# A change to a kernel

A Trainium2 kernel in raw Bass. Each change is traced through the code before it is run; then its result is given, and at the end why.

## The inputs

From the reference program:

~~~python
kernel_name = 'mk_adaln_d1_jaxref_r8_cb290e'
_drawn_inputs = setup_inputs
def setup_inputs(seed: int=0):
    np.random.seed(seed)
    _w = jnp.asarray
    def _L0_attn_setup():
        import jax, jax.numpy as jnp
        import numpy as np
        B, T, DM = (1, 1024, 128)
        DS, DC, EXP = (16, 4, 2)
        DI = DM * EXP
        key = jax.random.key(seed)
        ks = jax.random.split(key, 6)
        sc = lambda k, shape, s: jax.random.normal(k, shape, jnp.float32) * s
        return {'x': jax.random.normal(ks[0], (B, T, DM), jnp.float32), 'W_in': sc(ks[1], (DM, 2 * DI), 0.02), 'conv_w': sc(ks[2], (DI, 1, DC), 0.2), 'conv_b': jnp.zeros((DI,), jnp.float32), 'W_x': sc(ks[3], (DI, 2 * DS + 1), 0.02), 'A_log': jnp.log(jnp.arange(1, DS + 1, dtype=jnp.float32)), 'D': jnp.ones((DI,), jnp.float32), 'W_out': sc(ks[4], (DI, DM), 0.02)}
    _L0_attn_in = _L0_attn_setup()
    def _L0_ffn_setup():
        import jax, jax.numpy as jnp
        import numpy as np
        B, S, D = (4, 256, 128)
        E = 8
        TOPK = 2
        I = 938
        def _swiglu(x, gate_up, down):
            h = jnp.einsum('bsd,fd->bsf', x, gate_up)
            g, u = jnp.split(h, 2, axis=-1)
            return jnp.einsum('bsi,di->bsd', jax.nn.silu(g) * u, down)
        key = jax.random.key(seed)
        ks = jax.random.split(key, 6)
        scale = 1.0 / np.sqrt(D)
        return {'hidden_states': jax.random.normal(ks[0], (B, S, D), dtype=jnp.float32), 'gate_weight': jax.random.normal(ks[1], (E, D), dtype=jnp.float32) * scale, 'shared_gate_up': jax.random.normal(ks[2], (2 * I, D), dtype=jnp.float32) * scale, 'shared_down': jax.random.normal(ks[3], (D, I), dtype=jnp.float32) * (1.0 / np.sqrt(I)), 'experts_gate_up': jax.random.normal(ks[4], (E, 2 * I, D), dtype=jnp.float32) * scale, 'experts_down': jax.random.normal(ks[5], (E, D, I), dtype=jnp.float32) * (1.0 / np.sqrt(I))}
    _L0_ffn_in = _L0_ffn_setup()
    _L0_c = _w((lambda *s: np.random.randn(*s).astype(np.float32) * 0.05)(16, 128))
    _L0_wmod = _w((lambda *s: np.random.randn(*s).astype(np.float32) * 0.05)(128, 6 * 128) * 128 ** (-0.5))
    _d = {'L0_attn_x': _L0_attn_in['x'], 'L0_attn_W_in': _L0_attn_in['W_in'], 'L0_attn_conv_w': _L0_attn_in['conv_w'], 'L0_attn_conv_b': _L0_attn_in['conv_b'], 'L0_attn_W_x': _L0_attn_in['W_x'], 'L0_attn_A_log': _L0_attn_in['A_log'], 'L0_attn_D': _L0_attn_in['D'], 'L0_attn_W_out': _L0_attn_in['W_out'], 'L0_ffn_gate_weight': _L0_ffn_in['gate_weight'], 'L0_ffn_shared_gate_up': _L0_ffn_in['shared_gate_up'], 'L0_ffn_shared_down': _L0_ffn_in['shared_down'], 'L0_ffn_experts_gate_up': _L0_ffn_in['experts_gate_up'], 'L0_ffn_experts_down': _L0_ffn_in['experts_down'], 'L0_c': _L0_c, 'L0_wmod': _L0_wmod}
    _x0 = _d['L0_attn_x']
    _d['L0_attn_x'] = jax.random.normal(jax.random.fold_in(jax.random.key(seed), 1), (16, 256, 128), dtype=_x0.dtype)
    del _x0
    return _d
def setup_inputs(seed=0):
    import zlib
    import numpy as np
    out = dict(_drawn_inputs(seed))
    spreads = {'L0_attn_conv_b': (0.0, 0.1), 'L0_attn_D': (1.0, 0.2)}
    factors = {}
    for name, (base, spread) in spreads.items():
        noise = np.random.default_rng([zlib.crc32(name.encode()), seed]).standard_normal(out[name].shape)
        drawn = base * np.exp(spread * noise) if base else spread * noise
        out[name] = jnp.asarray(drawn.astype(out[name].dtype))
    for name, factor in factors.items():
        out[name] = (out[name] * factor).astype(out[name].dtype)
    return out
~~~

## The kernel

This version passes the check below. Parts that the changes do not touch are left out, as marked.

~~~python
from contextlib import ExitStack
import numpy as np
import concourse.bass as bass
from concourse import mybir
F32 = mybir.dt.float32
F32R = mybir.dt.float32r
I32 = mybir.dt.int32
U32 = mybir.dt.uint32
ALU = mybir.AluOpType
ACT = mybir.ActivationFunctionType
AX = mybir.AxisListType
P = 128
SEQS = 16
SEQ = 256
TOKENS = SEQS * SEQ
CH = TOKENS // P
G = 8
GC = CH // G
GS = SEQS // G
GT = GC * P
DI = 2 * P
NS = 16
XD = 2 * NS + 1
TAPS = 4
# ... lines 25 to 27 left out
E = 8
FF = 938
FC = 8
FL = FF - (FC - 1) * P
WC = 3 * FC * P
TILE = 512
TR = TILE // P
REGION = TOKENS + TILE
ROW = P + 2
# ... lines 37 to 39 left out
CONST = ("ident", "below7", "above7", "lvl6", "lvl5", "lvl4", "later16", "upto16", "before", "ones")
def constants():
# ... lines 42 to 47 left out
    mats = [u == t, u > t, u <= t, span(64), span(32), span(16), same & (u > t), same & (u >= t), u < t, u >= 0]
# ... lines 49 to 53 left out
    for want in (1, 0):
        cols = [np.full((P, 1), par == want) for par in (0, 1)]
        for half in LEVELS[1:]:
            for b in range(P // (2 * half)):
                cols.append((u // (2 * half) == b) & ((u // half) % 2 == want))
        roles.append(np.concatenate(cols, 1))
    expert = np.arange(E)[None, :] + 0 * u
    seg = np.tile(np.arange(GC) > 0, E)[None, :] & (u >= 0)
    many = np.arange(E)[None, :] * TILE + 0 * u
    small = np.concatenate([upto, equal, block, *roles, seg, E - expert, expert * REGION, many], 1)
    big = np.concatenate([np.broadcast_to(m, (P, P)) for m in mats], 1)
    token = (np.arange(CH)[None, :, None] * P + np.arange(P)[:, None, None]) * 2 + np.arange(2)[None, None, :]
    return (np.ascontiguousarray(big, np.float32), np.ascontiguousarray(small, np.float32),
            np.ascontiguousarray(token, np.float32))
SMALL = {}
_at = 0
for _name, _n in (("upto", BLK), ("equal", BLK), ("block", NB), ("upper", 9), ("lower", 9), ("seg", E * GC),
                  ("rev", E), ("region", E), ("many", E)):
# ... lines 72 to 78 stand in the diff
        def sb(name, shape, dt=F32):
            return ctx.enter_context(nc.sbuf_tensor(name, shape, dt))
        def sem(name):
            return ctx.enter_context(nc.semaphore(name))
        mods_dram = nc.dram_tensor("mods_dram", (SEQS, 4, P), F32, kind="Internal").ap()
        sorted_dram = nc.dram_tensor("sorted_dram", (E * REGION, ROW), F32, kind="Internal").ap()
        result_dram = nc.dram_tensor("result_dram", (2 * TOKENS, P), F32, kind="Internal").ap()
        mats = sb("mats", [P, len(CONST), P])
        M = {n: mats[:, i, :] for i, n in enumerate(CONST)}
        small = sb("small", [P, NSMALL])
        S = {n: small[:, o:o + k] for n, (o, k) in SMALL.items()}
        token2 = sb("token2", [P, CH, 2])
        w_in = sb("w_in", [P, 4, P])
        w_out = sb("w_out", [P, 2, P])
        w_x = sb("w_x", [P, 2, XD])
        cols = sb("cols", [P, 2, TAPS + 2])
        a_log = sb("a_log", [P, NS])
        a_neg = sb("a_neg", [P, NS])
# ... lines 97 to 100 left out
        sc_t = sb("sc_t", [P, SEQS])
        shift_a = sb("shift_a", [P, SEQS])
        scale_a = sb("scale_a", [P, SEQS])
# ... lines 104 to 109 left out
        X = sb("X", [P, CH, P])
# ... lines 111 to 159 left out
        plan = sb("plan", [P, 3, E], I32)
        cmp = sb("cmp", [P, E, E])
        pad = sb("pad", [P, TR, ROW])
        xh = sb("xh", [P, TILE], F32R)
        xl = sb("xl", [P, TILE], F32R)
        stage = sb("stage", [P, WC])
        w_hi = [sb(f"w_hi{i}", [P, WC], F32R) for i in range(2)]
        w_lo = [sb(f"w_lo{i}", [P, WC], F32R) for i in range(2)]
        sg = sb("sg", [P, 3, TILE])
        prod = sb("prod", [P, 3, TILE])
        ah = sb("ah", [P, 3, TILE], F32R)
        al = sb("al", [P, 3, TILE], F32R)
        y_sb = sb("y_sb", [P, TILE])
        gated = sb("gated", [P, TILE])
# ... lines 174 to 178 left out
        fin = [stage[:, k * GC * 2 * P:(k + 1) * GC * 2 * P] for k in range(3)]
        fin += [v[:].rearrange("p h t -> p (h t)") for v in (acc, xsT, sz, xs_tok, yT)]
        fin = [v.rearrange("p (j k d) -> p j k d", j=GC, k=2) for v in fin]
        PS = ctx.enter_context(nc.psum_tensor("PS", [P, 8, 512], F32))
        NARROW = {"gate": (5,), "up": (6,), "down": 7, "turn": 5}
        WIDE = {"gate": (0, 1, 2), "up": (3, 4, 5), "down": 6, "turn": 7}
        X_BANK = (0, 1, 1, 0)
        COUNTS = PS[:, 1, 0:2 * E]
        LAST_COUNTS = PS[:, 7, 0:2 * E]
        def bank(kind, where, c=0):
            b = where[kind]
# ... lines 190 to 196 stand in the diff
            cg_done levels_in pairs_in levels_exp pairs_exp pq_ready pqT_done pqT_ready cg_used pairs_ready
            m_done mT_ready mo_ready y_done y_ready o_done var_b eps_b rstd_b shift_b nx_b h2_ready h2_both h2T_done
            xh_ready xl_ready logits_done lg_ready soft_in soft_out picked_ready counts_done counts_read
            rows_ready sorted_out dve_chain raw_in split_hi split_done  piece_hi piece_done gate_done up_done silu_done prod_done
            ah_ready al_ready al_late down_done y_bank_done y_sb_ready yt_done y_out gated_free tile_in xt_done rh_ready
            rl_ready aux_read aux_moved results_out plan_ready pads_out final_added final_gated final_sum final_ready_dve final_ready_pool
            out_done gb_in""".split()
        names += [f"final_in{g}" for g in range(G)]
        s = {n: sem("s_" + n) for n in names}
        block = ctx.enter_context(nc.Block())
# ... lines 207 to 212 stand in the diff
        def tile_count(engine, e):
            return engine.value_load(plan[0:1, 0, bass.ds(e, 1)], min_val=1, max_val=MAX_TILES)
        def tiles_of(engine, e):
            tiles = tile_count(engine, e)
            first = engine.value_load(plan[0:1, 1, bass.ds(e, 1)], min_val=0, max_val=MAX_FIRST)
            return tiles, first
        @block.sync
        def _(sp):
            def load_raw(x):
                gu = a["w_gu"][bass.ds(x, 1)].rearrange("o d f -> (o d) f")
                dn = a["w_dn"][bass.ds(x, 1)].rearrange("o f d -> (o f) d")
                last = FC - 1
                sp.dma_start(stage[:, 0:FF], gu[:, 0:FF]).then_inc(s["raw_in"], 16)
                sp.dma_start(stage[:, FC * P:FC * P + FF], gu[:, FF:2 * FF]).then_inc(s["raw_in"], 16)
                sp.dma_start(stage[:, 2 * FC * P:2 * FC * P + last * P].rearrange("p (c d) -> p c d", d=P),
                             dn[0:last * P, :].rearrange("(c p) d -> p c d", p=P)).then_inc(s["raw_in"], 16)
                sp.dma_start(stage[0:FL, 2 * FC * P + last * P:WC], dn[last * P:FF, :]).then_inc(s["raw_in"], 16)
            x_view = a["x"].rearrange("(c p) d -> p c d", p=P)
            def load_x(c0, n):
# ... lines 232 to 249 stand in the diff
            sp.dma_start(mods_dram, mod_rows[:]).then_inc(s["mods_out"], 16)
            sp.wait_ge(s["stage_clear"], 1)
            load_raw(0)
            sp.wait_ge(s["mods_out"], 16)
            def load_tab(g):
                sp.dma_start(tab[:], mods_dram[bass.ds(g * GS, GS), 0:3, :].unsqueeze(0).to_broadcast(
                    [P, GS, 3, P])).then_inc(s["tab_in"], 16)
            def load_tab_g(g):
                sp.dma_start(tab_g[:], mods_dram[bass.ds(g * GS, GS), 3, :].unsqueeze(0).to_broadcast(
# ... lines 259 to 261 left out
            sp.dma_start(gb_all[:], mods_dram[:, 3, :].unsqueeze(0).to_broadcast([P, SEQS, P])).then_inc(s["gb_in"], 16)
            sp.wait_ge(s["split_done"], 1)
            load_raw(1)
            with sp.Fori(1, G) as g:
                sp.wait_ge(s["tab_free"], g)
# ... lines 267 to 296 stand in the diff
            out_view = a["out"].rearrange("(c p) d -> p c d", p=P)
            for g in range(G):
                sp.dma_start(fin[g], res[:, g * GC:(g + 1) * GC]).then_inc(s[f"final_in{g}"], 16)
            for q in range(G // 2):
                sp.wait_ge(s["final_ready_dve"], q + 1)
                apart(sp)
                sp.wait_ge(s["final_ready_pool"], q + 1)
                sp.dma_start(out_view[:, q * 2 * GC:(q + 1) * 2 * GC, :], X[:, q * 2 * GC:(q + 1) * 2 * GC, :]).then_inc(
                    s["out_done"], 16)
            sp.wait_ge(s["tile_in"], 16 * (count + 1))
            apart(sp)
            sp.wait_ge(s["out_done"], 16 * G // 2)
        @block.gpsimd
        def _(pool):
            V = nc.gpsimd
            def split_hi(x, buf):
                pool.wait_ge(s["raw_in"], 16 * NRAW * (x + 1))
                apart(pool)
                V.tensor_tensor(w_hi[buf][:], stage[:], M["ones"][:, 0:1].to_broadcast([P, WC]), ALU.mult).then_inc(
                    s["split_hi"], 1)
            def split_lo(x, buf):
                pool.wait_ge(s["split_hi"], x + 1)
                V.tensor_tensor(w_lo[buf][:], stage[:], w_hi[buf][:].bitcast(F32), ALU.subtract).then_inc(
                    s["split_done"], 1)
            def split_piece(g):
                n = WC // (G - 2)
                at = bass.ds((g - 1) * n, n)
                pool.wait_ge(s["raw_in"], 16 * NRAW * 2)
# ... lines 325 to 328 left out
                V.tensor_tensor(w_lo[1][:, at], stage[:, at], w_hi[1][:, at].bitcast(F32), ALU.subtract).then_inc(
                    s["piece_done"], 1)
            def low(I, c):
                pool.wait_ge(s["ah_ready"], I * FC + c + 1)
                V.tensor_tensor(al[:, c % 3, :], prod[:, c % 3, :], ah[:, c % 3, :].bitcast(F32),
                                ALU.subtract).then_inc(s["al_late"], 1)
            def head_root(step, c0, n):
                at = slice(c0, c0 + n)
                pool.wait_ge(s["var_a"], step)
                apart(pool)
                V.tensor_scalar_add(rstd_a[:, at], mv_a[:, at, 1], EPS).then_inc(s["eps_a"], 1)
                pool.wait_ge(s["eps_a"], step)
                V.tensor_tensor(rstd_a[:, at], rstd_a[:, at], minus_half[:, at], ALU.pow).then_inc(s["rstd_a"], 1)
                pool.wait_ge(s["rstd_a"], step)
                V.tensor_tensor(shift_n[:, at], rstd_a[:, at], away_a[:, at], ALU.mult).then_inc(s["shift_a"], 1)
# ... lines 344 to 351 left out
            def expand_c(g):
                full = [P, GC, BLK, NS]
                pool.wait_ge(s["dbc_ready"], g + 1)
                V.tensor_tensor(c_exp[:], dbc[:, :, 1 + NS:XD].unsqueeze(2).to_broadcast(full),
                                S["equal"].unsqueeze(1).unsqueeze(3).to_broadcast(full), ALU.mult).then_inc(
                    s["cexp_ready"], 1)
            def pairs_by_b(g):
                for k in range(2):
                    j0, j1 = k * GC // 2, (k + 1) * GC // 2
                    pool.wait_ge(s["cg_used"], 2 * g + k + 1)
                    V.tensor_tensor(pair[:, j0:j1], pair[:, j0:j1],
                                    dB[:, j0:j1].unsqueeze(2).to_broadcast([P, GC // 2, BLK, NS]),
                                    ALU.mult).then_inc(s["pairs_ready"], 1)
            def sort_rows(g, k):
                if k == 0:
                    pool.wait_ge(s["rows_ready"], g + 1)
                    apart(pool)
                for j in range(GC):
                    pool.indirect_dma_start(
                        out=sorted_dram, out_offset=bass.IndirectOffsetOnAxis(
                            ap=slot[:, k, j:j + 1].bitcast(U32), axis=0),
                        in_=h2[:, k, j, :], in_offset=None, bounds_check=E * REGION - 1,
                        oob_is_err=False).then_inc(s["sorted_out"], 16)
            def add_shared(g):
                pool.wait_ge(s["y_out"], g + 1)
# ... lines 377 to 382 stand in the diff
            pool.wait_ge(s["setup_mem"], 1)
# ... lines 384 to 400 stand in the diff
                    sort_rows(g - 1, 0)
                    sort_rows(g - 1, 1)
                    low(g - 1, 4)
                inverse_root(g)
                if prev:
                    low(g - 1, 5)
                if head:
                    expand_c(g + 1)
                if prev:
                    low(g - 1, 6)
                    low(g - 1, 7)
                    add_shared(g - 1)
# ... lines 413 to 423 stand in the diff
            pool.wait_ge(s["plan_ready"], 1)
            def results(i):
                pool.wait_ge(s["y_out"], SHARED + 1 + i)
                apart(pool)
                for r in range(TR):
                    pool.indirect_dma_start(
                        out=result_dram, out_offset=bass.IndirectOffsetOnAxis(
                            ap=aux_d[:, r:r + 1].bitcast(U32), axis=0),
                        in_=y_rows[:, r, :], in_offset=None, bounds_check=2 * TOKENS - 1,
                        oob_is_err=False).then_inc(s["results_out"], 16)
            def expert(e, buf, more):
                tiles, first = tiles_of(pool, e)
                if more:
                    pool.wait_ge(s["y_bank_done"], SHARED + first)
                    split_hi(e + 2, 1 - buf)
                    split_lo(e + 2, 1 - buf)
                with pool.Fori(0, tiles) as t:
                    results(first + t + 1)
            results(0)
            with pool.Fori(0, E // 2 - 1) as k:
# ... lines 444 to 460 left out
        def _(pe):
            def mm(out, lhsT, rhs, start=True, stop=True, **k):
                return nc.tensor.matmul(out, lhsT, rhs, start=start, stop=stop, **k)
# ... lines 464 to 520 left out
            def project_in(g, m, tailed):
# ... lines 522 to 527 left out
                mm(PS[:, X_BANK[m], :], w_in[:, m, :], hT[:]).then_inc(s["xz_done"], 1)
# ... lines 529 to 535 left out
            def turn_xs(g, first):
                if not first:
                    pe.wait_ge(s["y_ready"], 2 * g)
                for j in range(GC):
                    for h in range(2):
                        c0 = (j % 2) * DI + h * P
# ... lines 542 to 550 left out
            def sum_spans(g):
# ... lines 552 to 557 left out
                mm(PS[:, 2, 320:320 + GC * BLK], M["later16"], dl_upto[:].rearrange("p j a -> p (j a)")).then_inc(
# ... lines 559 to 592 left out
            def turn_h2(g, more):
                pe.wait_ge(s["h2_ready"], g + 1)
                if more:
# ... lines 596 to 599 left out
            def route(g):
                pe.wait_ge(s["xh_ready"], g + 1)
                pe.wait_ge(s["xl_ready"], g + 1)
                for j in range(GC):
                    o = PS[:, 1, j * E:(j + 1) * E]
                    mm(o, xl[:, j * P:(j + 1) * P], gate_hi[:], True, False)
                    mm(o, xh[:, j * P:(j + 1) * P], gate_lo[:], False, False)
                    last = mm(o, xh[:, j * P:(j + 1) * P], gate_hi[:], False, True)
                last.then_inc(s["logits_done"], 1)
            def count_picks(g, counts):
                pe.wait_ge(s["picked_ready"], g + 1)
                mm(counts[:, 0:E], M["before"], ranks[:, :, GC - 1])
                mm(counts[:, E:2 * E], M["ones"], ranks[:, :, GC - 1]).then_inc(s["counts_done"], 1)
            pe.wait_ge(s["c_in"], 32)
# ... lines 614 to 625 stand in the diff
            gather_c(0)
            def body(g, prev, head):
                if prev:
# ... lines 629 to 642 left out
                if prev:
                    count_picks(g - 1, COUNTS)
# ... lines 645 to 690 left out
            body(0, False, True)
            pe.wait_ge(s["split_done"], 1)
            apart(pe)
            with pe.Fori(1, G - 1) as g:
                body(g, True, True)
# ... lines 696 to 708 stand in the diff
            turn_result(G - 1, WIDE)
            def turn_tile(i):
# ... lines 711 to 717 left out
            def tile_body(buf, i):
                I = SHARED + i
                pe.wait_ge(s["rh_ready"], i + 1)
                for c in range(FC):
                    gate_up(buf, I, c, WIDE, (s["rl_ready"], i + 1) if c == 0 else None)
                    if c == 1:
                        turn_result(I - 1, WIDE)
                    if c >= 2:
                        down(buf, I, c - 2, WIDE)
# ... lines 727 to 730 left out
            def expert(e, buf, first=None):
                if first is None:
                    tiles, first = tiles_of(pe, e)
                else:
                    tiles = tile_count(pe, e)
                pe.wait_ge(s["split_done"], e + 2)
                apart(pe)
                with pe.Fori(0, tiles) as t:
                    tile_body(buf, first + t)
                return first + tiles
            with pe.Fori(0, E // 2 - 1) as k:
                expert(2 * k + 1, 0, expert(2 * k, 1))
            count = expert(E - 1, 0, expert(E - 2, 1))
            pe.wait_ge(s["rl_ready"], count + 1)
            turn_result(SHARED + count - 1, WIDE)
        @block.scalar
        def _(act):
            A = nc.scalar
            def silu(I, c, where):
                act.wait_ge(s["gate_done"], I * FC + c + 1)
                if where is NARROW and c >= 3:
                    act.wait_ge(s["prod_done"], I * FC + c - 2)
                A.activation(sg[:, c % 3, :], bank("gate", where, c), ACT.Silu).then_inc(s["silu_done"], 1)
            def high(I, c, where):
                act.wait_ge(s["prod_done"], I * FC + c + 1)
                if where is NARROW and c >= 3:
                    act.wait_ge(s["down_done"], I * (FC - 3) + c - 2)
                A.copy(ah[:, c % 3, :], product_in(where, c)).then_inc(s["ah_ready"], 1)
            def keep_result(I, where):
                act.wait_ge(s["y_bank_done"], I + 1)
                A.copy(y_sb[:], bank("down", where)).then_inc(s["y_sb_ready"], 1)
# ... lines 762 to 768 left out
            def last_tap(g, h):
                act.wait_ge(s["xz_done"], 4 * g + h + 1)
                src = PS[:, X_BANK[h], :]
                A.copy(xcp[:, h, :, TAPS - 1:], src.rearrange("p (q t) -> p q t", q=GS))
                A.activation(acc[:, h, :], src, ACT.Identity, bias=cols[:, h, TAPS:TAPS + 1],
                             scale=cols[:, h, TAPS - 1:TAPS]).then_inc(s["tap_ready"], 1)
            def silu_z(g, h, first=False):
# ... lines 776 to 778 left out
                A.activation(sz[:, h, :], PS[:, X_BANK[2 + h], :], ACT.Silu).then_inc(s["sz_ready"], 1)
            def silu_x(g, h, first=False):
# ... lines 781 to 783 left out
                A.activation(xsT[:, h, :], acc[:, h, :], ACT.Silu).then_inc(s["xs_ready"], 1)
            def softplus(g):
                act.wait_ge(s["nabs_ready"], g + 1)
                A.activation(sp1[:], sp0[:], ACT.Exp).then_inc(s["exp1_done"], 1)
                act.wait_ge(s["exp1_done"], g + 1)
                A.activation(sp2[:], sp1[:], ACT.Ln, bias=1.0).then_inc(s["soft_ready"], 1)
            def keep_xs(g):
                for k in range(2):
                    act.wait_ge(s["xst_done"], 2 * g + k + 1)
                    A.copy(xs_tok[:, 2 * k:2 * k + 2, :].rearrange("p j d -> p (j d)"), PS[:, 3 + k, :]).then_inc(
                        s["xst_ready"], 1)
            def level_decays(g):
                act.wait_ge(s["levels_in"], g + 1)
                A.activation(lev[:], lev[:], ACT.Exp).then_inc(s["levels_exp"], 1)
            def pair_decays(g):
                for k in range(2):
                    act.wait_ge(s["pairs_in"], 2 * g + k + 1)
                    v = pair[:, 2 * k:2 * k + 2].rearrange("p j a n -> p (j a n)")
                    A.activation(v, v, ACT.Exp).then_inc(s["pairs_exp"], 1)
            def keep_factors(g):
                for k in range(2):
                    act.wait_ge(s["pqT_done"], 2 * g + k + 1)
                    A.copy(pqT[:, k].rearrange("p j t -> p (j t)"), PS[:, 3 + k, :]).then_inc(s["pqT_ready"], 1)
            def keep_next(g):
                act.wait_ge(s["m_done"], g + 1)
                A.copy(mT[:, :, 1, :], PS[:, 2, 0:GS * P].rearrange("p (q t) -> p q t", q=GS)).then_inc(
                    s["mo_ready"], 1)
            def keep_h2(g, first):
# ... lines 812 to 814 left out
                A.copy(xh[:], PS[:, 0, :]).then_inc(s["xh_ready"], 1)
            def copy_h2(g):
                act.wait_ge(s["h2_ready"], g + 1)
                A.copy(h2[:, 1, :, 0:P], h2[:, 0, :, 0:P]).then_inc(s["h2_both"], 1)
            def head_norm(g, seen):
                act.wait_ge(s["shift_a"], seen)
                for j in range(GC):
                    c = bass.ds(g * GC + j, 1)
                    last = A.activation(nx_a[:, j, :], X[:, c, :].rearrange("p o d -> p (o d)"), ACT.Identity,
                                        bias=shift_n[:, c], scale=rstd_a[:, c])
                last.then_inc(s["nx_ready"], 1)
            def tail_norm(g):
                act.wait_ge(s["shift_b"], g + 1)
                for j in range(GC):
                    c = bass.ds(g * GC + j, 1)
                    last = A.activation(nx_b[:, j, :], X[:, c, :].rearrange("p o d -> p (o d)"), ACT.Identity,
                                        bias=shift_b[:, j:j + 1], scale=rstd_b[:, j:j + 1])
                last.then_inc(s["nx_b"], 1)
            def exp_and_ln():
                A.preload_act_table_set("natural_log_exp_and_others")
# ... lines 835 to 846 stand in the diff
            silu_z(0, 1, True)
# ... lines 848 to 861 stand in the diff
                if prev:
                    silu(g - 1, 0, NARROW)
# ... lines 864 to 866 left out
                if prev:
                    silu(g - 1, 1, NARROW)
                    copy_h2(g - 1)
                    silu(g - 1, 2, NARROW)
# ... lines 871 to 876 stand in the diff
                    last_tap(g + 1, 0)
                if prev:
                    silu(g - 1, 4, NARROW)
                    high(g - 1, 1, NARROW)
                if head:
                    last_tap(g + 1, 1)
                if prev:
                    high(g - 1, 2, NARROW)
                    silu(g - 1, 5, NARROW)
                    silu(g - 1, 6, NARROW)
# ... lines 887 to 889 left out
                if prev:
                    high(g - 1, 3, NARROW)
                    high(g - 1, 4, NARROW)
# ... lines 893 to 895 left out
                if prev:
                    silu(g - 1, 7, NARROW)
                    high(g - 1, 5, NARROW)
# ... lines 899 to 902 left out
                if prev:
                    high(g - 1, 6, NARROW)
                if head:
                    keep_xs(g + 1)
                if prev:
                    high(g - 1, 7, NARROW)
# ... lines 909 to 914 left out
            body(0, False, True)
            with act.Fori(1, G - 1) as g:
# ... lines 917 to 926 stand in the diff
                act.wait_ge(s["xt_done"], i + 1)
                A.copy(xh[:], PS[:, 7, :]).then_inc(s["rh_ready"], 1)
                act.wait_ge(s["aux_moved"], i + 1)
                A.copy(aux_next[:], xin[:, :, P:P + 2]).then_inc(s["aux_read"], 1)
            def move_aux(i):
                act.wait_ge(s["results_out"], 64 * (i + 1))
                act.wait_ge(s["aux_read"], i + 2)
                A.copy(aux_w[:], aux_next[:, :, 0])
                A.copy(aux_d[:], aux_next[:, :, 1]).then_inc(s["aux_moved"], 1)
            split_tile(0)
            with act.Fori(0, E) as e:
                tiles, first = tiles_of(act, e)
                with act.Fori(0, tiles) as t:
                    i = first + t
                    silu(SHARED + i, 0, WIDE)
                    for c in range(FC):
                        if c + 1 < FC:
                            silu(SHARED + i, c + 1, WIDE)
                        high(SHARED + i, c, WIDE)
# ... lines 946 to 950 left out
        def _(dve):
# ... lines 952 to 964 left out
            def moments(src, n, stats, mv, away, done):
# ... lines 966 to 973 left out
                V.tensor_scalar_mul(away, mv[:, :, 0], -1.0).then_inc(done, 1)
            def product(I, c, where):
                dve.wait_ge(s["silu_done"], I * FC + c + 1)
                dve.wait_ge(s["up_done"], I * FC + c + 1)
                if where is NARROW and 3 <= c < CUT + 3:
                    dve.wait_ge(s["al_ready"], I * CUT + c - 2)
                elif where is NARROW and c >= CUT + 3:
                    dve.wait_ge(s["al_late"], I * (FC - CUT) + c - CUT - 2)
                V.tensor_tensor(product_in(where, c), bank("up", where, c), sg[:, c % 3, :], ALU.mult).then_inc(
                    s["prod_done"], 1)
            def low(I, c, where):
                dve.wait_ge(s["ah_ready"], I * FC + c + 1)
                V.tensor_tensor(al[:, c % 3, :], product_in(where, c), ah[:, c % 3, :].bitcast(F32),
                                ALU.subtract).then_inc(s["al_ready"], 1)
            def head_moments(c0, n):
                at = slice(c0, c0 + n)
                moments(lambda j: X[:, c0 + j, :], n, stats_a[:, at, :], mv_a[:, at, :], away_a[:, at], s["var_a"])
# ... lines 991 to 1070 left out
            def residual(g):
# ... lines 1072 to 1074 left out
                xg = X[:, bass.ds(g * GC, GC), :]
# ... lines 1076 to 1080 left out
            def second_norm(g, first):
# ... lines 1082 to 1084 left out
                if not first:
                    dve.wait_ge(s["sorted_out"], 16 * 2 * GC * g)
                V.tensor_tensor(by_seq(h2[:, 0, :, 0:P]), by_seq(nx_b[:]), bc(tab[:, :, 1:2, :], seq),
                                ALU.add).then_inc(s["h2_ready"], 1)
# ... lines 1089 to 1094 stand in the diff
            def take_logits(g):
                dve.wait_ge(s["logits_done"], g + 1)
                V.tensor_copy(lg[:].rearrange("p j e -> p (j e)"), PS[:, 1, 0:GC * E]).then_inc(s["lg_ready"], 1)
                dve.wait_ge(s["lg_ready"], g + 1)
            ge = [P, GC, E]
            def pick(g):
                rev = bc(S["rev"].unsqueeze(1), ge)
                for k in range(2):
                    src = lg if k == 0 else r2
                    link(V.tensor_reduce(top[:, k, :], src[:], AX.X, ALU.max))
                    if k == 0:
                        V.tensor_tensor(ex[:], lg[:], bc(top[:, 0, :].unsqueeze(2), ge), ALU.subtract).then_inc(
                            s["soft_in"], 1)
                    link(V.tensor_tensor(r1[:], src[:], bc(top[:, k, :].unsqueeze(2), ge), ALU.is_equal))
                    link(V.tensor_tensor(r1[:], r1[:], rev, ALU.mult))
                    link(V.tensor_reduce(top[:, 2, :], r1[:], AX.X, ALU.max))
# ... lines 1111 to 1117 left out
            def weights(g):
                dve.wait_ge(s["soft_out"], g + 1)
                link(V.tensor_reduce(top[:, 3, :], ex[:], AX.X, ALU.add))
                V.reciprocal(top[:, 4, :], top[:, 3, :])
                link(V.tensor_tensor(r1[:], ex[:], oh[:, 1], ALU.mult))
                link(V.tensor_reduce(top[:, 5, :], r1[:], AX.X, ALU.add))
                link(V.tensor_tensor(top[:, 5, :], top[:, 5, :], top[:, 4, :], ALU.mult))
                link(V.scalar_tensor_tensor(top[:, 6, :], top[:, 4, :], 1e-8, top[:, 5, :], ALU.add, ALU.add))
                link(V.reciprocal(top[:, 7, :], top[:, 6, :]))
            def place(g, counts):
# ... lines 1128 to 1134 left out
                for k in range(2):
                    V.tensor_tensor(h2[:, k, :, P], top[:, 4 + k, :], top[:, 7, :], ALU.mult)
                    V.tensor_copy(h2[:, k, :, P + 1],
                                  token2[:, bass.ds(g * GC, GC), k:k + 1].rearrange("p j o -> p (j o)"))
                    last = V.tensor_tensor(oh[:, k], oh[:, k], ranks[:].rearrange("p e j -> p j e"), ALU.mult)
                link(last)
                link(V.tensor_reduce(top[:, 8:10, :], oh[:], AX.X, ALU.add))
                V.tensor_copy(slot[:], top[:, 8:10, :]).then_inc(s["rows_ready"], 1)
            def gate_shared(g, where):
# ... lines 1144 to 1147 left out
                V.tensor_tensor(gated[:].rearrange("p (q k d) -> p q k d", q=GS, k=2),
                                bank("turn", where).rearrange("p (q k d) -> p q k d", q=GS, k=2),
                                bc(tab_g[:].unsqueeze(2), seq), ALU.mult).then_inc(s["y_out"], 1)
                dve.wait_ge(s["y_out"], g + 1)
                apart(dve)
                V.engine_nop().then_inc(s["tab_g_free"], 1)
            dve.wait_ge(s["x_in"], 16)
# ... lines 1155 to 1162 stand in the diff
            link(V.tensor_copy(mod_rows[:, 3, :], rows[:, 3, :]))
            for k, m in enumerate((0, 3)):
                V.tensor_scalar(mod_tmp[:, k, :], mod_rows[:, m, :], 0.0, 2.0, ALU.is_ge, ALU.mult)
# ... lines 1166 to 1171 left out
            last.then_inc(s["mods_rows"], 1)
            dve.wait_ge(s["consts_in"], 16 * NCONST)
            V.tensor_copy(base[:], S["region"])
            link(V.tensor_copy(gate_hi[:], gate_w[:]))
            link(V.tensor_tensor(gate_lo[:], gate_w[:], gate_hi[:].bitcast(F32), ALU.subtract))
# ... lines 1177 to 1196 stand in the diff
                    pick(g - 1)
                sum_pairs(g)
                if prev:
                    product(g - 1, 1, NARROW)
                spread_pairs(g)
                add_pairs(g)
                if prev:
                    weights(g - 1)
                    place(g - 1, COUNTS)
                    product(g - 1, 2, NARROW)
                    low(g - 1, 0, NARROW)
# ... lines 1208 to 1224 stand in the diff
                    take_dbc(g + 1)
                if prev:
                    low(g - 1, 3, NARROW)
                if head:
                    negate_step(g + 1)
                if prev:
                    product(g - 1, 6, NARROW)
# ... lines 1232 to 1234 left out
                if prev:
                    product(g - 1, 7, NARROW)
# ... lines 1237 to 1247 left out
            body(0, False, True)
            before = chain["n"]
            with dve.Fori(1, G - 1) as g:
                chain["base"], chain["n"] = (g - 1) * PER_BODY + before, 0
                body(g, True, True)
                assert chain["n"] == PER_BODY, chain["n"]
            chain["base"], chain["n"] = (G - 2) * PER_BODY + before, 0
            body(G - 1, True, False)
# ... lines 1256 to 1263 stand in the diff
            link(V.tensor_tensor(cmp[:], bc(plan_f[:, 3, :].unsqueeze(2), [P, E, E]),
                                 bc(S["many"].unsqueeze(1), [P, E, E]), ALU.is_gt))
            link(V.tensor_reduce(plan_f[:, 0, :], cmp[:], AX.X, ALU.add))
            link(V.tensor_scalar(plan_f[:, 0, :], plan_f[:, 0, :], 1.0, None, ALU.max))
            link(V.tensor_tensor_scan(plan_f[:, 1, :], M["ones"][:, 0:E], plan_f[:, 0, :], 0.0, ALU.mult, ALU.add))
            link(V.tensor_tensor(plan_f[:, 1, :], plan_f[:, 1, :], plan_f[:, 0, :], ALU.subtract))
# ... lines 1270 to 1277 stand in the diff
                dve.wait_ge(s["rh_ready"], i + 1)
                V.tensor_tensor(xl[:], PS[:, 7, :], xh[:].bitcast(F32), ALU.subtract).then_inc(s["rl_ready"], 1)
# ... lines 1280 to 1286 left out
            with dve.Fori(0, E) as e:
                tiles, first = tiles_of(dve, e)
                with dve.Fori(0, tiles) as t:
                    i = first + t
                    product(SHARED + i, 0, WIDE)
                    for c in range(FC):
                        if c == 2:
                            give_rows(i)
                        if c + 1 < FC:
                            product(SHARED + i, c + 1, WIDE)
# ... lines 1297 to 1302 left out
            for step in range(G + 2):
                if step < G:
                    dve.wait_ge(s[f"final_in{step}"], 16)
# ... lines 1306 to 1322 left out
def kernel(L0_attn_x, L0_attn_W_in, L0_attn_conv_w, L0_attn_conv_b, L0_attn_W_x, L0_attn_A_log, L0_attn_D,
# ... lines 1324 to 1328 left out
    big, small, token = constants()
# ... lines 1330 to 1352 left out
~~~

## The check

Each version is built for the chip and then run in the instruction-level simulator with its race detector on. The run must end, and the outputs must be finite and agree with the reference within bounds. A version can fail by a data race, a semaphore race, a deadlock, NaN or inf, wrong values, a read of memory that it has not written, or a refusal by the build. The simulator fills memory that was never written with NaN and refuses most reads of bytes that still belong to an earlier tile.

## Change 1, to the kernel above

~~~diff
--- before.py
+++ after.py
@@ -72,7 +72,7 @@
     SMALL[_name] = (_at, _n)
     _at += _n
 NSMALL = _at
-NCONST = 9
+NCONST = 6
 def adaln_block(nc, a):
     ctx = ExitStack()
     with ctx:
@@ -190,7 +190,7 @@
             return PS[:, b if isinstance(b, int) else b[c % len(b)], :]
         def product_in(where, c):
             return prod[:, c % 3, :] if where is NARROW else bank("up", where, c)
-        names = """passed consts_in x_in c_in setup_mem stage_clear silu_c mods_pe mods_rows mods_out a_neg_ready
+        names = """passed first_in consts_in x_in c_in setup_mem stage_clear silu_c mods_pe mods_cols mods_rows mods_out a_neg_ready
             tab_in tab_free tab_g_in tab_g_free
             var_a eps_a rstd_a shift_a nx_ready nxT_done hT_ready xz_done tap_ready conv_done sz_ready xs_ready
             dbc_done dbc_ready xst_done xst_ready nabs_ready exp1_done soft_ready delta_ready cexp_ready spans_done
@@ -207,6 +207,8 @@
         def apart(engine):
             engine.sem_inc(s["passed"], 1)
         CUT = FC // 2
+        NFIRST = 3
+        EARLY = 14
         NRAW = 4
         MAX_TILES = TOKENS // TILE
         MAX_FIRST = 2 * TOKENS // TILE + E
@@ -232,18 +234,19 @@
                 sp.dma_start(X[:, c0:c0 + n, :], x_view[:, c0:c0 + n, :]).then_inc(s["x_in"], 16)
             def const(dst, src):
                 sp.dma_start(dst, src).then_inc(s["consts_in"], 16)
+            def first(dst, src):
+                sp.dma_start(dst, src).then_inc(s["first_in"], 16)
             load_x(0, GC)
-            sp.wait_ge(s["x_in"], 16)
             sp.dma_start(c_t[:], a["c_t"]).then_inc(s["c_in"], 16)
             sp.dma_start(stage[:, 0:6 * P], a["L0_wmod"]).then_inc(s["c_in"], 16)
-            const(mats[:].rearrange("p m t -> p (m t)"), a["big"])
-            const(w_in[:].rearrange("p m t -> p (m t)"), a["L0_attn_W_in"])
-            const(cols[:], a["cols"].rearrange("(h p) d -> p h d", p=P))
+            first(mats[:].rearrange("p m t -> p (m t)"), a["big"])
+            first(w_in[:].rearrange("p m t -> p (m t)"), a["L0_attn_W_in"])
+            first(cols[:], a["cols"].rearrange("(h p) d -> p h d", p=P))
+            const(w_x[:], a["L0_attn_W_x"].rearrange("(h p) d -> p h d", p=P))
+            const(a_log[:], a["a_log"].to_broadcast([P, NS]))
             const(small[:], a["small"])
             const(token2[:], a["token"])
             const(w_out[:], a["L0_attn_W_out"].rearrange("(h p) d -> p h d", p=P))
-            const(w_x[:], a["L0_attn_W_x"].rearrange("(h p) d -> p h d", p=P))
-            const(a_log[:], a["a_log"].to_broadcast([P, NS]))
             const(gate_w[:], a["gate_t"])
             load_x(GC, CH - GC)
             sp.wait_ge(s["mods_rows"], 1)
@@ -267,30 +270,35 @@
                 load_tab(g)
                 sp.wait_ge(s["tab_g_free"], g)
                 load_tab_g(g)
+            def pad_rows(e):
+                row = sp.value_load(plan[0:1, 2, bass.ds(e, 1)], min_val=0, max_val=(E - 1) * REGION + TOKENS)
+                sp.dma_start(sorted_dram[bass.ds(row, TILE)].rearrange("(p r) d -> p (r d)", p=P),
+                             pad[:].rearrange("p r d -> p (r d)")).then_inc(s["pads_out"], 16)
+            sp.wait_ge(s["split_done"], 2)
+            load_raw(2)
             sp.wait_ge(s["plan_ready"], 1)
             sp.wait_ge(s["setup_mem"], 2)
-            for e in range(E):
-                row = sp.value_load(plan[0:1, 2, e:e + 1], min_val=e * REGION, max_val=e * REGION + TOKENS)
-                sp.dma_start(sorted_dram[bass.ds(row, TILE)].rearrange("(p r) d -> p (r d)", p=P),
-                             pad[:].rearrange("p r d -> p (r d)")).then_inc(s["pads_out"], 16)
-            sp.wait_ge(s["pads_out"], 16 * E)
+            pad_rows(0)
             sp.wait_ge(s["sorted_out"], 16 * 2 * CH)
             def load_tile(row, i):
                 sp.wait_ge(s["aux_read"], i + 1)
                 sp.dma_start(xin[:].rearrange("p r d -> p (r d)"),
                              sorted_dram[bass.ds(row, TILE)].rearrange("(p r) d -> p (r d)", p=P)).then_inc(
                     s["tile_in"], 16)
-            def expert(e, more):
+            def expert(e):
                 tiles, first = tiles_of(sp, e)
-                if more:
-                    sp.wait_ge(s["split_done"], e + 2)
-                    load_raw(e + 2)
+                sp.wait_ge(s["pads_out"], 16 * (e + 1))
                 with sp.Fori(0, tiles) as t:
                     load_tile(e * REGION + t * TILE, first + t)
                 return first + tiles
-            with sp.Fori(0, E - 1) as e:
-                expert(e, True)
-            count = expert(E - 1, False)
+            with sp.Fori(0, E - 2) as e:
+                expert(e)
+                pad_rows(e + 1)
+                sp.wait_ge(s["split_done"], e + 3)
+                load_raw(e + 3)
+            expert(E - 2)
+            pad_rows(E - 1)
+            count = expert(E - 1)
             load_tile(0, count)
             sp.wait_ge(s["results_out"], 64 * (count + 1))
             res = result_dram.rearrange("(c p k) d -> p c k d", p=P, k=2)
@@ -377,6 +385,9 @@
                 x = X[:, bass.ds(g * GC, GC), :].rearrange("p j d -> p (j d)")
                 V.tensor_tensor(x, x, gated[:], ALU.add).then_inc(s["gated_free"], 1)
             V.memset(minus_half[:], -0.5)
+            V.memset(stage[:, FF:FC * P], 0.0)
+            V.memset(stage[:, FC * P + FF:2 * FC * P], 0.0)
+            V.memset(stage[:, (3 * FC - 1) * P:WC], 0.0).then_inc(s["stage_clear"], 1)
             V.memset(gated[:], 0.0).then_inc(s["gated_free"], 1)
             V.memset(pad[:], 0.0).then_inc(s["setup_mem"], 1)
             V.memset(xcp[:, :, :, 0:TAPS - 1], 0.0)
@@ -384,17 +395,13 @@
             V.memset(pad[:, :, P + 1:P + 2], float(NOWHERE)).then_inc(s["setup_mem"], 1)
             pool.wait_ge(s["setup_mem"], 2)
             head_root(1, 0, GC)
-            pool.wait_ge(s["mods_pe"], 1)
-            V.memset(stage[:], 0.0).then_inc(s["stage_clear"], 1)
             pool.wait_ge(s["consts_in"], 16 * NCONST)
-            head_root(2, GC, GC)
             expand_c(0)
-            split_hi(0, 0)
-            head_root(3, 2 * GC, CH - 2 * GC)
+            head_root(2, GC, EARLY)
             def body(g, prev, head):
                 pairs_by_b(g)
                 if not prev:
-                    split_lo(0, 0)
+                    head_root(3, GC + EARLY, CH - GC - EARLY)
                 if prev and head:
                     split_piece(g)
                 if prev:
@@ -413,11 +420,11 @@
             body(0, False, True)
             with pool.Fori(1, G - 1) as g:
                 body(g, True, True)
-            body(G - 1, True, False)
             pool.wait_ge(s["piece_done"], G - 2)
             apart(pool)
             pool.sem_inc(s["split_hi"], 1)
             pool.sem_inc(s["split_done"], 1)
+            body(G - 1, True, False)
             sort_rows(G - 1, 0)
             sort_rows(G - 1, 1)
             add_shared(G - 1)
@@ -614,12 +621,12 @@
             pe.wait_ge(s["silu_c"], 1)
             mm(PS[:, 2, 0:SEQS], stage[:, 0:P], sc_t[:])
             mm(PS[:, 2, SEQS:2 * SEQS], stage[:, P:2 * P], sc_t[:])
-            mm(PS[0:SEQS, 1, :], sc_t[:], stage[:, 2 * P:6 * P]).then_inc(s["mods_pe"], 1)
-            pe.wait_ge(s["consts_in"], 16 * NCONST)
+            mm(PS[0:SEQS, 6, :], sc_t[:], stage[:, 2 * P:6 * P]).then_inc(s["mods_pe"], 1)
+            pe.wait_ge(s["first_in"], 16 * NFIRST)
             turn_x(0, True, False)
-            pe.wait_ge(s["mods_rows"], 1)
             for m in range(4):
                 project_in(0, m, False)
+            pe.wait_ge(s["consts_in"], 16 * NCONST)
             project_x(0)
             turn_xs(0, True)
             sum_spans(0)
@@ -696,13 +703,13 @@
             body(G - 1, True, False)
             route(G - 1)
             for c in range(FC + 2):
-                if c == 1:
-                    pe.wait_ge(s["lg_ready"], G)
-                    count_picks(G - 1, LAST_COUNTS)
                 if c == 2:
                     pe.wait_ge(s["y_out"], G - 1)
                 if c < FC:
                     gate_up(0, G - 1, c, WIDE)
+                if c == 2:
+                    pe.wait_ge(s["lg_ready"], G)
+                    count_picks(G - 1, LAST_COUNTS)
                 if c >= 2:
                     down(0, G - 1, c - 2, WIDE)
             pe.wait_ge(s["counts_read"], G)
@@ -835,12 +842,15 @@
             def router_exp(g):
                 act.wait_ge(s["soft_in"], g + 1)
                 A.activation(ex[:], ex[:], ACT.Exp).then_inc(s["soft_out"], 1)
+            def split_high():
+                act.wait_ge(s["raw_in"], 16 * NRAW)
+                A.copy(w_hi[0][:], stage[:]).then_inc(s["split_hi"], 1)
             act.wait_ge(s["c_in"], 32)
             A.activation(sc_t[:], c_t[:], ACT.Silu).then_inc(s["silu_c"], 1)
-            act.wait_ge(s["consts_in"], 16 * NCONST)
             head_norm(0, 1)
-            act.wait_ge(s["mods_rows"], 1)
+            act.wait_ge(s["mods_cols"], 1)
             modulate(0)
+            act.wait_ge(s["first_in"], 16 * NFIRST)
             last_tap(0, 0)
             last_tap(0, 1)
             silu_z(0, 0, True)
@@ -848,14 +858,12 @@
             silu_x(0, 0, True)
             silu_x(0, 1, True)
             exp_and_ln()
+            act.wait_ge(s["consts_in"], 16 * NCONST)
             A.activation(a_neg[:], a_log[:], ACT.Exp).then_inc(s["a_neg_ready"], 1)
             softplus(0)
             keep_xs(0)
             level_decays(0)
             pair_decays(0)
-            def step(I, c, where):
-                silu(I, c, where)
-                high(I, c, where)
             def body(g, prev, head):
                 if head:
                     head_norm(g + 1, 3 if prev else 2)
@@ -871,6 +879,8 @@
                     router_exp(g - 1)
                     high(g - 1, 0, NARROW)
                 keep_next(g)
+                if not prev:
+                    split_high()
                 if prev:
                     silu(g - 1, 3, NARROW)
                 if head:
@@ -917,10 +927,13 @@
                 body(g, True, True)
             body(G - 1, True, False)
             copy_h2(G - 1)
+            silu(G - 1, 0, WIDE)
             for c in range(FC):
-                if c == 1:
+                if c + 1 < FC:
+                    silu(G - 1, c + 1, WIDE)
+                if c == 0:
                     router_exp(G - 1)
-                step(G - 1, c, WIDE)
+                high(G - 1, c, WIDE)
             keep_result(G - 1, WIDE)
             act.wait_ge(s["plan_ready"], 1)
             def split_tile(i):
@@ -1089,6 +1102,14 @@
                 dve.wait_ge(s["h2_ready"], g + 1)
                 apart(dve)
                 V.engine_nop().then_inc(s["tab_free"], 1)
+            def split_low(k):
+                n = WC // 3
+                at = slice(k * n, (k + 1) * n)
+                if k == 0:
+                    dve.wait_ge(s["split_hi"], 1)
+                last = V.tensor_tensor(w_lo[0][:, at], stage[:, at], w_hi[0][:, at].bitcast(F32), ALU.subtract)
+                if k == 2:
+                    last.then_inc(s["split_done"], 1)
             def low_x(g):
                 dve.wait_ge(s["xh_ready"], g + 1)
                 V.tensor_tensor(xl[:], PS[:, 0, :], xh[:].bitcast(F32), ALU.subtract).then_inc(s["xl_ready"], 1)
@@ -1155,8 +1176,8 @@
             head_moments(0, GC)
             dve.wait_ge(s["mods_pe"], 1)
             V.tensor_copy(shift_a[:], PS[:, 2, 0:SEQS])
-            V.tensor_scalar_add(scale_a[:], PS[:, 2, SEQS:2 * SEQS], 1.0)
-            rows = PS[0:SEQS, 1, :].rearrange("p (m d) -> p m d", m=4)
+            V.tensor_scalar_add(scale_a[:], PS[:, 2, SEQS:2 * SEQS], 1.0).then_inc(s["mods_cols"], 1)
+            rows = PS[0:SEQS, 6, :].rearrange("p (m d) -> p m d", m=4)
             V.tensor_copy(mod_rows[:, 1, :], rows[:, 1, :])
             V.tensor_scalar_add(mod_rows[:, 2, :], rows[:, 2, :], 1.0)
             V.tensor_copy(mod_rows[:, 0, :], rows[:, 0, :])
@@ -1177,20 +1198,21 @@
             V.memset(aux_w[:], 0.0)
             V.memset(aux_d[:], NOWHERE).then_inc(s["aux_moved"], 1)
             dve.wait_ge(s["setup_mem"], 2)
+            dve.wait_ge(s["first_in"], 16 * NFIRST)
             conv(0, 0)
             conv(0, 1)
+            dve.wait_ge(s["x_in"], 32)
+            head_moments(GC, EARLY)
             dve.wait_ge(s["a_neg_ready"], 1)
             link(V.tensor_scalar_mul(a_neg[:], a_neg[:], -1.0))
-            dve.wait_ge(s["x_in"], 32)
-            head_moments(GC, GC)
             take_dbc(0)
             negate_step(0)
             make_delta(0)
+            head_moments(GC + EARLY, CH - GC - EARLY)
             level_exponents(0)
             pair_exponents(0)
             factors(0)
             pairs_by_c(0)
-            head_moments(2 * GC, CH - 2 * GC)
             def body(g, prev, head):
                 if prev:
                     product(g - 1, 0, NARROW)
@@ -1208,17 +1230,23 @@
                 if head:
                     conv(g + 1, 0)
                 gate_y(g, 0)
+                if not prev:
+                    split_low(0)
                 if prev:
                     product(g - 1, 3, NARROW)
                     low(g - 1, 1, NARROW)
                     low(g - 1, 2, NARROW)
                 gate_y(g, 1)
+                if not prev:
+                    split_low(1)
                 if prev:
                     product(g - 1, 4, NARROW)
                 if head:
                     conv(g + 1, 1)
                 residual(g)
                 tail_moments(g)
+                if not prev:
+                    split_low(2)
                 if prev:
                     product(g - 1, 5, NARROW)
                 if head:
@@ -1256,8 +1284,8 @@
             g = G - 1
             pick(g)
             product(g, 0, WIDE)
+            weights(g)
             low(g, 0, WIDE)
-            weights(g)
             place(g, LAST_COUNTS)
             dve.wait_ge(s["counts_read"], G)
             link(V.tensor_tensor(plan_f[:, 3, :], base[:], S["region"], ALU.subtract))
@@ -1270,8 +1298,10 @@
             V.tensor_copy(plan[:, 2, :], base[:])
             V.tensor_copy(plan[:, 0:2, :], plan_f[:, 0:2, :]).then_inc(s["plan_ready"], 1)
             V.engine_nop().then_inc(s["aux_read"], 1)
+            product(g, 1, WIDE)
             for c in range(1, FC):
-                product(g, c, WIDE)
+                if c + 1 < FC:
+                    product(g, c + 1, WIDE)
                 low(g, c, WIDE)
             gate_shared(g, WIDE)
             def take_tile(i):
~~~

### Trace

**Step 1. The hunks.**
- NCONST goes from 9 to 6. New semaphores are `first_in` and `mods_cols`, with NFIRST=3 and EARLY=14.
- SP start: three loads move to `first_in`, two constants move up, and `sp.wait_ge(s["x_in"], 16)` after `load_x(0, GC)` is gone.
- SP end: `pad_rows` runs per expert, and `load_raw(2)` moves ahead of the plan (`pads_out`, `split_done`, `raw_in`, `stage`).
- Pool: three partial memsets of `stage` come at the start. `split_hi(0)`/`split_lo(0)` leave, the `head_root` ranges change, and the `sem_inc` pair moves ahead of `body(G-1)`.
- PE: the modulation rows move from bank 1 to bank 6, the waits are regrouped, and the last `count_picks` (bank 7) moves.
- ACT: new `split_high`, waits regrouped, and the last shared tile is pipelined one chunk ahead.
- DVE: new `split_low` in thirds, `mods_cols`, moved moments, and a reordered tail.

**Step 2. Constant counts.** On `first_in`: mats, w_in, cols, so 3 = NFIRST. On `consts_in`: w_x, a_log, small, token2, w_out, gate_w, so 6 = NCONST. Every wait asks for 48 or 96, the full totals. Readers: the PE waits `first_in` before `turn_x` (ident) and `project_in` (w_in), and `consts_in` before `project_x`. ACT waits `first_in` before `last_tap` (cols) and `consts_in` before reading `a_log`. DVE waits for both before `conv`. Pool waits `consts_in` before `expand_c`. All are covered.

**Step 3. x_in.** `load_x(0, GC)` increments `x_in` by 16. Next come c_t, wmod, three `first` and six `const` loads, then `load_x(GC, CH - GC)`, which adds another 16 to the same semaphore. Does any SP wait now stand between the two? The first remaining one is `sp.wait_ge(s["mods_rows"], 1)`, after the second load. Both X loads can therefore be in flight together. DVE does `dve.wait_ge(s["x_in"], 16)` and then `head_moments(0, GC)`, reading X[:, 0:4].

With 128 partitions each load spreads over 16 DMA engines, each adding 1. The Trainium skill's DMA page says that issue order on one queue is not completion order, and that two DMAs in flight on one semaphore can satisfy a wait for the first with part of the second's increments. Example: 15 engines have finished the first load, one is late, and one engine has finished its share of the second: 15+1=16. The wait passes with some partitions of X[:, 0:4] not landed.

Could the second load depend on DVE passing this wait? Its issue follows only DMA starts, so nothing ties it. The removed wait was the line that kept the value 16 unambiguous. The kernel elsewhere uses separate `final_in{g}` semaphores where loads are in flight together and waited for one by one. This one stays open: a wait that different increments can meet.

**Step 4. Clearing stage.** The memsets cover 938:1024, 1962:2048 and 2944:3072. wmod fills 0:768, which is disjoint. `load_raw` writes 0:938, 1024:1962, 2048:2944 and partitions 0:42 of 2944:3072. Only the last overlaps a memset, and SP waits `stage_clear` first. The PE's reads of wmod are finished, since `mods_rows` follows `mods_pe` on DVE. All padding gets zeros before the split.

**Step 5. Split 0.** ACT waits raw_in>=64. `load_raw(1)` needs split_done>=1, so only the first four DMAs can give 64. ACT increments `split_hi` to 1, and DVE waits for it, subtracts columns 0:1024, 1024:2048, 2048:3072 and increments `split_done` to 1. Could Pool's `sem_inc(split_hi)` meet DVE's wait? It needs six `piece_done`, hence raw_in>=128, hence split_done>=1. Ordered. Does body(0) lock? ACT reaches `split_high` after `keep_next(0)`; DVE reaches `split_low(0)` after `gate_y(0, 0)`, and neither printed order needs the split earlier.

**Step 6. Split 1 and later.** The pieces run for g=1..6, n=512, filling 3072 columns. Then split_hi=2 and split_done=2. SP reloads `stage` only after that. `split_lo(2)` waits split_hi>=3, met by 1+1+1. Raw indices: 2 up front, then e+3 for e=0..5, which is 3..8. None is missed. Before expert 1's tiles SP waits split_done>=3, given by Pool's expert 0, whose raw 2 is already loaded.

**Step 7. Pads.** Pad 0 is issued and waited at 16, pad 1 goes after expert 0's tile loads and is waited at 32, and pad 7 is waited at 128. One is in flight at a time, unlike `x_in`. Pad e+1 starts at row (e+1)*4608 or above, while expert e reads at most e*4608+4095. The largest end is 36352+512=36864=E*REGION, in bounds.

**Step 8. Banks.** Bank 6 holds the rows. The next printed user is NARROW "up" in body 1, behind split_done>=1, which DVE raises after reading the rows. Bank 1 is then free for `project_in`. Bank 2 columns are read before `mods_cols`, and ACT's `modulate` waits for that. `turn_x`'s bank is left out.

**Step 9. Root ranges.** The ranges are 0:4, 4:18, 18:32, matching moments steps 1, 2, 3. `head_norm(1, 2)` reads chunks 4:8, inside step 2. Later ones wait for 3.

**Step 10. Last shared tile.** ACT: silu 0, silu 1, router exp, high 0. DVE: product 0, weights, low 0, place, then products 1 to 7, each one ahead of its low. The PE issues `gate_up` 2 and `count_picks` before `down` 0, so place gets its counts without circular waiting. Before silu(c+1) rewrites a slot of sg, ACT's high(c-1) has waited for product c-1, later than product c-2. No fault shows.

**Step 11. Weighing.** The one fault is in step 3: `dve.wait_ge(s["x_in"], 16)` can be met by a mixture of increments from two unordered loads. It lies at the very start, ahead of everything else. The data read beneath it is also unprotected, but the ambiguous wait comes first. The remaining doubt is whether the checker treats one queue's completions as ordered. The forecast is a semaphore race.

Verdict before the run: it fails with a semaphore race (chance of passing: 22 in 100).

### Result

The version failed with a semaphore race.

~~~text
SemaphoreRace: SP (I-64) increments semaphore 103:s_x_in from 16 to 32 and is not ordered after DVE (I-2889)'s wait for it >= 16, which can be met by SP (I-52) (incremented it to 16) and also by this update: on hardware the wait may pass after either.
~~~

## Trying a fix

Step 3 found this fault. `I-52` is the first X load, `I-64` is `load_x(GC, CH - GC)`, and `I-2889` is DVE's wait for 16 on semaphore 103. The repair here orders the second load after the first one's full increment; a wait directly before it leaves the constant loads unheld.

~~~diff
--- before.py
+++ after.py
@@ -249,4 +249,5 @@
             const(w_out[:], a["L0_attn_W_out"].rearrange("(h p) d -> p h d", p=P))
             const(gate_w[:], a["gate_t"])
+            sp.wait_ge(s["x_in"], 16)
             load_x(GC, CH - GC)
             sp.wait_ge(s["mods_rows"], 1)
~~~

Before the second X load, SP now waits until all 16 increments of the first have arrived. The increments towards 32 are thus ordered after those that DVE's wait for 16 counts. The new wait depends only on a load already issued, so it adds no deadlock. `c_in`, `first_in` and `consts_in` are waited for at full totals. The remaining risk is a later fault that this one hid, in the reordered pads, the weight splits or the left-out lines. Chance of passing: 85 in 100.

The patched version failed with a data race.

~~~text
PsumBankConflict: PSUM bank conflict (core 0): DVE READ(PS) and the earlier PE WRITE(PS) both use PSUM bank 1, partitions 0-31, and nothing orders them: the earlier instruction is PE instruction #1182 and engine DVE is only synchronized with PE instructions through #1173. Two engines may not access one 2048-byte PSUM bank within the same 32-partition quadrant at the same time, reads included and whether or not their bytes overlap (here partitions 0-127 on PE and 0-127 on DVE): the bank is one single-ported RAM per partition and the hardware does not arbitrate. On trn2 the NEFF runs to completion and NRT reports TRAINIUM_NC_ERROR_TYPE_PSUM_COLLISION (NRT_EXEC_COMPLETED_WITH_ERR, code 1004), a colliding read can return corrupted data and a colliding Activation or DVE write is mostly dropped; measured for every pairing of a PE write, an Activation read or write and a DVE read or write in one block, clean across quadrants and across banks. Order the two with a semaphore wait, or put them on different banks. (neuron-cc's scheduler fences such pairs, in a pass concourse does not run; Tile 
~~~

### A second try, on top of the first

The first fault is gone; another that it hid now shows. The message, cut at its end, names a DVE read and the earlier PE write #1182, both in bank 1, with DVE synchronized with PE only through #1173. The likely pair is the logits read in `take_logits(G - 1)` and chunk 1 of the last shared tile. `route(G - 1)` writes the logits into bank 1, and `WIDE` gate chunk 1 writes the same bank. Before the change, PE waited for `lg_ready` at `c == 1`, ahead of that chunk. The `count_picks` hunk moved the wait behind `gate_up` of chunk 2. Step 10 missed this. The repair here puts the logits read before chunk 1 again; `count_picks` uses bank 7 and can stay later.

~~~diff
--- before.py
+++ after.py
@@ -705,4 +705,6 @@
             route(G - 1)
             for c in range(FC + 2):
+                if c == 1:
+                    pe.wait_ge(s["lg_ready"], G)
                 if c == 2:
                     pe.wait_ge(s["y_out"], G - 1)
@@ -710,5 +712,4 @@
                     gate_up(0, G - 1, c, WIDE)
                 if c == 2:
-                    pe.wait_ge(s["lg_ready"], G)
                     count_picks(G - 1, LAST_COUNTS)
                 if c >= 2:
~~~

PE can write bank 1 for chunk 1 only after DVE has copied the last logits out. That copy needs `logits_done` from `route(G - 1)`, already issued, so no cycle arises. `count_picks` keeps its new place and still follows the `lg_ready` wait in program order. The remaining risks are another bank shared with left-out code, and the reordered pads and expert loads, which no run has reached yet. Chance of passing: 80 in 100.

The patched version passed the check.

The run confirms that both patches together pass; the patched version was not run on a chip. They cure both faults. They give up the overlap of the two `X` loads and of chunk 1 with the logits read. The second try guessed at left-out lines. Its "which no run has reached yet" is unproven of `load_raw(2)`: SP issues it before `plan_ready`, once Pool has made its `sem_inc` pair ahead of `body(G-1)`.

## Why change 1 failed

Two rules decide the case. The first is in the Trainium skill's DMA page: two DMAs in flight on one semaphore can meet a wait meant for the first, and nothing orders completions across engines. Before the change, SP's wait right after `load_x(0, GC)` kept the second load from being issued until the first had landed.

The second is in the skill's PSUM page: two engines may not use one bank and quadrant at once, even at different columns. Before the change, `pe.wait_ge(s["lg_ready"], G)` stood ahead of `gate_up` 1. Afterwards nothing between `route(G - 1)` and that chunk's write made PE wait for the logits copy. That this copy is the read named rests on left-out lines, but the wait's return let the version pass.

A chip would be exposed to the first fault too: the skill's DMA page reports stale partitions on trn2 from such a shared semaphore. This kernel was not run on a chip.

The trace in hindsight. The forecast was right, and step 3 decided it, with the removed wait and the sum 15+1=16. Step 10 is false in "No fault shows". Change 1 moves `pe.wait_ge(s["lg_ready"], G)` from before `gate_up` 1 to after `gate_up` 2. WIDE "gate" is `(0, 1, 2)`, so chunk 1 goes to bank 1, where `take_logits` reads `PS[:, 1, 0:GC * E]`. The second run reported a conflict in that bank, and the patched version puts the wait back at `c == 1`. Step 11's "The one fault is in step 3" falls with it. Step 8 leaves `turn_x`'s bank open. The result settles step 11's doubt for these two loads: their increments, though from one queue, are not taken as ordered for this wait.

To carry over. When a wait between two DMAs that increment one semaphore is removed, check every lower-valued wait on it: mixed increments can meet it, even from one queue, unless the second DMA is ordered after that wait or after the increments that it counts. When a wait moves later, list the PSUM banks that the engine uses in the gap and which other engines may still be using them in the same quadrants.
